# A change to a kernel

A Trainium2 kernel in raw Bass. Each change is traced through the code before it is run; then its result is given, and at the end why.

## The inputs

From the reference program:

~~~python
kernel_name = 'mk_seq_postln_d1_jaxref_r4_b829c3'
~~~

The reference program's inputs, by name, type and shape:

~~~text
L0_attn_x: float32 [8, 512, 256]
L0_attn_norm1_w: float32 [256]
L0_attn_norm1_b: float32 [256]
L0_attn_gate_w: float32 [256, 512]
L0_attn_gate_b: float32 [512]
L0_attn_state_w: float32 [256, 256]
L0_attn_state_b: float32 [256]
L0_attn_out_w: float32 [256, 256]
L0_attn_out_b: float32 [256]
L0_attn_norm2_w: float32 [256]
L0_attn_norm2_b: float32 [256]
L0_attn_mlp_w1: float32 [256, 1024]
L0_attn_mlp_b1: float32 [1024]
L0_attn_mlp_w2: float32 [1024, 256]
L0_attn_mlp_b2: float32 [256]
L0_ffn_ln_gamma: float32 [256]
L0_ffn_ln_beta: float32 [256]
L0_ffn_abel_w: float32 [256, 256]
L0_ffn_abel_b: float32 [256]
L0_ffn_moe_gate_w: float32 [256, 8]
L0_ffn_moe_gate_b: float32 [8]
L0_ffn_ew1: float32 [8, 256, 512]
L0_ffn_eb1: float32 [8, 512]
L0_ffn_ew2: float32 [8, 512, 256]
L0_ffn_eb2: float32 [8, 256]
L0_ffn_gens: float32 [3, 256, 256]
L0_ffn_gc_w: float32 [512, 1]
L0_ffn_gc_b: float32 [1]
~~~

## The kernel

This version passes the check below. Parts that the changes do not touch are left out, as marked.

~~~python
import concourse.bass as bass
from concourse import mybir
from contextlib import ExitStack
F32 = mybir.dt.float32
BF16 = mybir.dt.bfloat16
I32 = mybir.dt.int32
U32 = mybir.dt.uint32
ALU = mybir.AluOpType
ACT = mybir.ActivationFunctionType
AX = mybir.AxisListType
P = 128
BATCHES, TOKENS, D = 8, 512, 256
KC = D // P
TT = TOKENS // P
# ... lines 15 to 18 left out
FC = FE // P
# ... lines 20 to 23 left out
REGION = NTILES * P
HOME, FIRST = 2 * D, 2 * D + 2
# ... lines 26 to 32 stand in the diff
def split_product(nc, dst, lhs, rhs, terms, start=True, stop=True):
    n, last = 0, None
    total = 3 * terms
    for k in range(terms):
        for a, b in ((0, 0), (0, 1), (1, 0)):
            last = nc.tensor.matmul(dst, lhs(a, k), rhs(b, k), start=start and n == 0,
# ... lines 39 to 41 left out
GENS = 3
SQ_MAX = 20
R177 = 177.0 ** 0.5
C3 = 2.0 / 3.0
C1, C2 = C3 * (1 + R177) / 88, C3 * (1 + R177) / 352
C4 = (-271 + 29 * R177) / (315 * C3)
C5, C6 = 11 * (-1 + R177) / (1260 * C3), 11 * (-9 + R177) / (5040 * C3)
C7 = (89 - R177) / (5040 * C3 * C3)
CY2 = (857 - 58 * R177) / 630
def phase_a(nc, t, kept, scratch, added):
    (ident, gamma, beta, wdense, wtop, gate_part, tef, tile_expert, tile_row, nowhere, turnmat) = [kept[n] for n in (
        "ident", "gamma", "beta", "wdense", "wtop", "gate_part", "tef", "tile_expert", "tile_row", "nowhere", "turnmat")]
    ab_dram, abx_dram, zs_dram = scratch["abel"], scratch["abx"], scratch["zs"]
    ctx = ExitStack()
    with ctx:
        def sb(name, shape, dt=F32):
            return ctx.enter_context(nc.sbuf_tensor(name, shape, dt))
# ... lines 59 to 61 left out
        def sem(name):
            used.append(ctx.enter_context(nc.semaphore(name)))
            return used[-1]
        neg_half = sb("neg_half", [P, 2 * TT])
        eps_t = sb("eps_t", [P, TT])
        n1w, n1b = sb("n1w", [P, KC]), sb("n1b", [P, KC])
# ... lines 68 to 72 left out
        state_b_row = sb("state_b_row", [P, D])
        vectors = [(n1w, "n1w"), (n1b, "n1b"), (n2w, "n2w"), (n2b, "n2b"), (gate_b, "gate_b"),
# ... lines 75 to 82 left out
        weights = [(gate_w, "gate_w", KC, 2 * D), (state_w, "state_w", KC, D), (out_w, "out_w", KC, D),
# ... lines 84 to 87 left out
        mean_b = sb("mean_b", [P, 1])
# ... lines 89 to 101 left out
        x_in = sb("x_in", [P, 2, TT, D])
        x_ob = sb("x_ob", [P, TT, D])
        x_res = sb("x_res", [P, 2, TT, D])
        st1, mv1, rs1 = sb("st1", [P, TT, 6]), sb("mv1", [P, TT, 2]), sb("rs1", [P, TT])
# ... lines 106 to 108 left out
        z1 = sb("z1", [P, TT, D])
        xn = sb("xn", [P, KC, TOKENS])
        xn_s = sb("xn_s", [P, 2, KC, TOKENS], BF16)
# ... lines 112 to 127 left out
        MAT = GENS * KC * D
# ... lines 129 to 134 left out
        A, A2, U, L, X, aT = [shared[:, n * MAT:(n + 1) * MAT].rearrange("p (g k d) -> p g k d", g=GENS, k=KC)
                              for n in range(6)]
# ... lines 137 to 143 stand in the diff
        abx = staged[:, 0, TT * D:2 * TT * D].rearrange("p (t d) -> p t d", t=TT)
        z4T_s = staged[:, 1, TT * D:2 * TT * D].bitcast(BF16).rearrange("p (k n) -> p k n", k=2 * KC)
# ... lines 146 to 164 left out
        bank = [pb(f"bank{k}", [P, 512]) for k in range(8)]
        def token_pair(k):
            return bank[k][:, :].rearrange("p (t d) -> p t d", t=2)
        vec_in, w_head, w_tail = sem("vec_in"), sem("w_head"), sem("w_tail")
        w_in = [sem("w_in_even"), sem("w_in_odd")]
        mean_done, ident_done = sem("mean_done"), sem("ident_done")
        x_loaded = sem("x_loaded")
        st1_r, mv1_r, ve1_r, rs1_r, z1_r = [sem(n) for n in ("st1_r", "mv1_r", "ve1_r", "rs1_r", "z1_r")]
        st2_r, mv2_r, ve2_r, rs2_r, z2_r = [sem(n) for n in ("st2_r", "mv2_r", "ve2_r", "rs2_r", "z2_r")]
        st3_r, mv3_r, ve3_r, rs3_r, z4_r = [sem(n) for n in ("st3_r", "mv3_r", "ve3_r", "rs3_r", "z4_r")]
        zT_done, xn_r, xn_head, xn_tail = [sem(n) for n in ("zT_done", "xn_r", "xn_head", "xn_tail")]
        gate_done, g_r, xg_r, g_head, g_tail, gg_head, gg_tail = [sem(n) for n in (
            "gate_done", "g_r", "xg_r", "g_head", "g_tail", "gg_head", "gg_tail")]
        zz_done, az_r, rz_r, ez_r, lz_r, delta_r, decay_r = [sem(n) for n in (
            "zz_done", "az_r", "rz_r", "ez_r", "lz_r", "delta_r", "decay_r")]
# ... lines 180 to 194 left out
        lg_r, picked_r, rank_done, pos_r, first_r, home_r, seen_r, route_r = [sem(n) for n in (
            "lg_r", "picked_r", "rank_done", "pos_r", "first_r", "home_r", "seen_r", "route_r")]
# ... lines 197 to 202 stand in the diff
        LAST = BATCHES - 1
        LAG = 2
        def mat(k):
            return bank[k][:, :].rearrange("p (c d) -> p c d", c=KC)
        block = ctx.enter_context(nc.Block())
        @block.sync
        def _(sp):
            def load_x(i, par):
                wait(sp, z1_r, TT * (i - 1))
                sp.dma_start(x_in[:, par], t["x"][i].rearrange("(t p) d -> p t d", p=P)).then_inc(x_loaded, 16)
            def lay_biases(i, par):
                wait(sp, x1_r, 2 * i)
                sp.dma_start(x_ob[:, :, :], row4("out_b_row")).then_inc(ob_set, 16)
                wait(sp, v_r, 2 * (i - 1))
                sp.dma_start(x_res[:, par], row4("mlp_b2_row")).then_inc(b2_set, 16)
# ... lines 218 to 230 left out
                sp.dma_start(abx_dram[j].rearrange("(t p) d -> p t d", p=P), abx).then_inc(abx_stored, 16)
            sp.dma_start(A, t["gens"].rearrange("g (k p) n -> p g k n", p=P)).then_inc(gens_in, 16)
# ... lines 233 to 254 stand in the diff
                if i >= LAG:
                    turn_rows(i - LAG)
# ... lines 257 to 264 left out
        def _(pool):
            nc.gpsimd.memset(ident[:, :], 0.0).then_inc(ident_done, 1)
            nc.gpsimd.memset(neg_half[:, :], -0.5)
            nc.gpsimd.memset(eps_t[:, :], EPS).then_inc(ident_done, 1)
            pool.wait_ge(ident_done, 2)
            nc.gpsimd.affine_select(out=ident[:, :], in_=ident[:, :], compare_op=ALU.not_equal, fill=1.0,
                                    base=0, pattern=[[-1, P]], channel_multiplier=1).then_inc(ident_done, 1)
# ... lines 272 to 277 stand in the diff
            nc.gpsimd.memset(rows[:, :, :, HOME:ROW], 0.0)
            nc.gpsimd.memset(ones[:, :], 1.0).then_inc(const_r, 1)
# ... lines 280 to 283 left out
            for e in range(NE):
                nc.gpsimd.memset(ebase[:, e:e + 1], float(e * REGION // P)).then_inc(const_r, 1)
# ... lines 286 to 290 left out
            pool.wait_ge(fill_r, 1)
            nc.gpsimd.memset(fill[:, :, HOME:HOME + 2].bitcast(I32), NOWHERE).then_inc(fill_r, 1)
# ... lines 293 to 303 stand in the diff
                                        ve3[:, :, :].rearrange("p a t -> p (a t)"), neg_half[:, :], ALU.pow)\
                    .then_inc(rs3_r, 1)
            def add_x(i, par):
                src = t["x"][i].rearrange("(t p) d -> p t d", p=P)
                pool.wait_ge(ob_set, 16 * i + 16)
                nc.gpsimd.dma_start(x_ob[:, :, :], src, accum_op=ALU.add).then_inc(xob_r, 16)
                pool.wait_ge(b2_set, 16 * i + 16)
                nc.gpsimd.dma_start(x_res[:, par], src, accum_op=ALU.add).then_inc(xb2_r, 16)
            def add_x1(j, par):
                pool.wait_ge(x1_r, 2 * j + 2)
                pool.wait_ge(xb2_r, 16 * j + 16)
                nc.gpsimd.dma_start(x_res[:, par], x1[:, :, :], accum_op=ALU.add).then_inc(xres_r, 16)
            def send(j):
# ... lines 317 to 319 left out
                nc.gpsimd.iota(rows[:, j % 2, :, HOME:HOME + 2].bitcast(I32), [[P, TT], [0, 1]], base=j * TOKENS,
# ... lines 321 to 325 left out
                for r in range(2):
                    for n in range(TT):
                        nc.gpsimd.indirect_dma_start(
# ... lines 329 to 335 stand in the diff
                add_x(i, i % 2)
                if i < LAST:
                    rstd(mv1, ve1_r, rs1, rs1_r, mv1_r, i + 1)
                if i > 0:
                    rstd3(i - 1)
                rstd(mv2, ve2_r, rs2, rs2_r, mv2_r, i)
# ... lines 342 to 350 left out
        def _(act):
            def weight_heads(ns):
                for n in ns:
                    tile, _, k, width = weights[n]
                    act.wait_ge(w_in[n % 2], 16 * (n // 2) + 16)
                    nc.scalar.activation(tile[:, 0],
                                         staged[:, n % 2, 0:k * width].rearrange("p (k n) -> p k n", k=k),
                                         ACT.Copy).then_inc(w_head, 1)
# ... lines 359 to 390 stand in the diff
                    wait(act, g_tail if c < KC else gg_tail, i)
                    dst = g if c < KC else gg
                    nc.scalar.activation(dst[:, c % KC], bank[c][:, :], ACT.Silu,
                                         bias=gate_b[:, c:c + 1]).then_inc(g_r, 1)
                act.wait_ge(g_r, 4 * i + 4)
                wait(act, b_done, 2 * i)
                nc.scalar.activation(gg_s[:, 0], gg[:, :, :], ACT.Copy).then_inc(gg_head, 1)
            def norm2(j):
                for c in range(KC):
                    act.wait_ge(z2T_done, 2 * j + c + 1)
                    wait(act, xn2_tail, j)
                    nc.scalar.activation(xn2[:, c], bank[5 + c][:, :], ACT.Identity, bias=n2b[:, c:c + 1],
                                         scale=n2w[:, c:c + 1]).then_inc(xn2_r, 1)
            def magnitudes(i):
                act.wait_ge(zz_done, i + 1)
                wait(act, delta_r, i)
                nc.scalar.activation(az[:, :], bank[4][:, :], ACT.Abs, bias=mean_b[:, :]).then_inc(az_r, 1)
                nc.scalar.activation(rz[:, :], bank[4][:, :], ACT.Relu, bias=mean_b[:, :]).then_inc(rz_r, 1)
            def decays(i):
                nc.scalar.preload_act_table_set("natural_log_exp_and_others")
                act.wait_ge(az_r, i + 1)
                nc.scalar.activation(az[:, :], az[:, :], ACT.Exp, scale=-1.0).then_inc(ez_r, 1)
                act.wait_ge(ez_r, i + 1)
                nc.scalar.activation(az[:, :], az[:, :], ACT.Ln, bias=1.0).then_inc(lz_r, 1)
                act.wait_ge(delta_r, i + 1)
                wait(act, y_r, 2 * i)
                nc.scalar.activation(decay[:, :], delta[:, :], ACT.Exp, scale=-1.0).then_inc(decay_r, 1)
            def gelus(j, ks):
                for k in ks:
                    act.wait_ge(m_done, HC * j + k + 1)
                    wait(act, h_tail, HC * j + k + 1 - HR)
                    nc.scalar.activation(hf[:, k % HR], bank[5 + (2 + k) % 3][:, :], ACT.Gelu,
                                         bias=mlp_b1[:, k:k + 1]).then_inc(hf_r, 1)
                    act.wait_ge(hf_r, HC * j + k + 1)
                    nc.scalar.activation(h_s[:, 0, k], hf[:, k % HR], ACT.Copy).then_inc(h_head, 1)
            def us(i):
                for c in range(KC):
                    act.wait_ge(u_done, 2 * i + c + 1)
                    wait(act, q_r, 2 * i)
                    nc.scalar.activation(u[:, c], bank[c][:, :], ACT.Identity,
                                         bias=state_b[:, c:c + 1]).then_inc(u_r, 1)
            def y_heads(i):
                act.wait_ge(y_r, 2 * i + 2)
                wait(act, out_done, 2 * i)
                nc.scalar.activation(y_s[:, 0], y[:, :, :], ACT.Copy).then_inc(y_head, 1)
            def row_heads(j):
# ... lines 437 to 439 left out
                nc.scalar.activation(rows[:, j % 2, :, 0:D], z4[:, :, :], ACT.Copy).then_inc(rows_head, 1)
            def branch_gelus(j):
                wait(act, ab_stored[j % 2], 16 * (j // 2))
                wait(act, part_r, TT * (j - 1))
                wait(act, abx_r, TT * (j - 1))
# ... lines 445 to 457 stand in the diff
                    if i >= LAG:
# ... lines 459 to 469 stand in the diff
            gelus(LAST, range(0, HC // 2))
            branch_gelus(LAST - 1)
# ... lines 472 to 477 left out
        def _(dve):
# ... lines 479 to 485 left out
            def link(*ins):
                mark(*ins)
                after_mark()
            def absolute_rows(m, n):
                nc.vector.tensor_reduce(rows_sum[:, n], m.rearrange("p g k n -> p (g k) n"), AX.X, ALU.add,
# ... lines 491 to 502 stand in the diff
                    src = staged[:, n % 2, 0:k * width].rearrange("p (k n) -> p k n", k=k)
                    if name == "state_w":
                        dve.wait_ge(w_in[n % 2], 16 * (n // 2) + 16)
                        nc.vector.reduce_sum(mean_col[:, :], src, AX.X).then_inc(mean_done, 1)
                    dve.wait_ge(w_head, n + 1)
# ... lines 508 to 517 stand in the diff
            link(*[nc.vector.tensor_scalar(hits[:, n], thr[:, n], norm_all[:, n:n + 1], None, ALU.is_lt)
                   for n in range(2)])
            nc.vector.reduce_sum(hit[:, :], hits[:, :, :], AX.X).then_inc(sq_r, 1)
            dve.wait_ge(sq_r, 1)
# ... lines 522 to 552 stand in the diff
                                    1.0 / D, None, ALU.mult).then_inc(mean_done, 1)
            dve.wait_ge(mean_done, 4)
            nc.vector.tensor_copy(mean_w[:, 0], mean_full[:, :, :]).then_inc(mean_done, 1)
# ... lines 556 to 574 stand in the diff
                    nc.vector.scalar_tensor_tensor(tok_l[:, k], tok_f[:, k], gamma[:, k:k + 1], tok_h[:, k, 0:TW],
                                                   ALU.mult, ALU.subtract).then_inc(tok_r, 1)
# ... lines 577 to 580 left out
                nc.vector.tensor_tensor(tok_bf[:, :], tok_b[:, :], bank[5][0:1, 0:TW], ALU.add).then_inc(bias_r, 1)
# ... lines 582 to 584 left out
                nc.vector.tensor_tensor(tok_bl[:, :], tok_bf[:, :], bias2[0:1, 0:TW], ALU.subtract)\
                    .then_inc(bias_r, 1)
                dve.wait_ge(const_r, 4 + NE + 4)
                link(nc.vector.tensor_copy(iota8[:, :], iota8i[:, :]),
# ... lines 589 to 619 stand in the diff
                    dve.wait_ge(xob_r, 16 * j + 16)
                    wait(dve, xres_r, 16 * j)
# ... lines 622 to 624 left out
                stats(x1, st2, st2_r, mv2, mv2_r, j)
            def norm2_rows(j):
                wait(dve, z2T_done, 2 * j)
                dve.wait_ge(rs2_r, j + 1)
                normalise(z2, x1, mv2, rs2, z2_r)
            def norm2_split(j):
                dve.wait_ge(xn2_r, 2 * j + 2)
                wait(dve, m_done, HC * j)
                split(xn2_s, xn2[:, :, :], xn2_head, xn2_tail, j)
            def gates(i):
                dve.wait_ge(g_r, 4 * i + 2)
                nc.vector.tensor_tensor(g[:, :, :], g[:, :, :], xn[:, :, :], ALU.mult).then_inc(xg_r, 1)
                dve.wait_ge(xg_r, i + 1)
                wait(dve, u_done, 2 * i)
                split(g_s, g[:, :, :], g_head, g_tail, i)
            def gate_tails(i):
                dve.wait_ge(gg_head, i + 1)
                nc.vector.tensor_tensor(gg_s[:, 1], gg[:, :, :], gg_s[:, 0], ALU.subtract).then_inc(gg_tail, 1)
# ... lines 643 to 648 left out
            def gelu_tail(j, k):
                dve.wait_ge(h_head, HC * j + k + 1)
                nc.vector.tensor_tensor(h_s[:, 1, k], hf[:, k % HR], h_s[:, 0, k], ALU.subtract).then_inc(h_tail, 1)
            def scans(i):
                for c in range(KC):
                    dve.wait_ge(b_done, 2 * i + c + 1)
                    dve.wait_ge(u_r, 2 * i + c + 1)
                    nc.vector.scalar_tensor_tensor(q[:, c], bank[2 + c][:, :], state_b[:, c:c + 1], u[:, c],
                                                   ALU.add, ALU.mult).then_inc(q_r, 1)
                for c in range(KC):
                    dve.wait_ge(q_r, 2 * i + c + 1)
                    nc.vector.tensor_tensor(q[:, c], q[:, c], delta[:, :], ALU.mult).then_inc(dq_r, 1)
# ... lines 661 to 667 left out
                nc.vector.tensor_tensor(y_s[:, 1], y[:, :, :], y_s[:, 0], ALU.subtract).then_inc(y_tail, 1)
            def norm3(j, par):
# ... lines 670 to 680 left out
                nc.vector.tensor_scalar(ve3[:, 0], mv3[:, :, 1], 0.25, 0.25 * EPS, ALU.mult, ALU.add).then_inc(ve3_r, 1)
# ... lines 682 to 692 left out
            def logit_rows(j):
                for n in range(TT):
                    dve.wait_ge(gelu_r, TT * j + n + 1)
                    nc.vector.tensor_copy(logits[:, n], bank[n][:, D:TW]).then_inc(lg_r, 1)
                dve.wait_ge(lg_r, 2 * TT * j + TT)
                for n in range(TT):
                    nc.vector.tensor_tensor(logits[:, n], logits[:, n], bank[n][:, TW:TW + NE], ALU.add).then_inc(lg_r, 1)
# ... lines 700 to 741 left out
            def dots(j):
                wait(dve, part_r, TT * j)
                for n in range(TT):
                    dve.wait_ge(gelu_r, TT * j + n + 1)
                    nc.vector.scalar_tensor_tensor(scrap[:, n], abel[j % 2][:, n], 1.0, gc1_row[:, :], ALU.mult,
                                                   ALU.mult, accum_out=gate_part[:, j * TT + n:j * TT + n + 1])\
                        .then_inc(part_r, 1)
            def sums(j):
                wait(dve, abx_stored, 16 * j)
                for n in range(TT):
                    nc.vector.scalar_tensor_tensor(abx[:, n], v[:, n], rs3[:, 0, n:n + 1], abel[j % 2][:, n],
                                                   ALU.mult, ALU.add).then_inc(abx_r, 1)
            def routed(j, gj):
# ... lines 755 to 759 left out
                if j >= 0:
                    top_floats(j)
# ... lines 762 to 769 stand in the diff
                    row_tails(j)
                if i > 0:
                    norm2_split(i - 1)
                gates(i)
# ... lines 774 to 779 stand in the diff
                if j >= 0:
# ... lines 781 to 792 stand in the diff
                if i > 0:
# ... lines 794 to 846 left out
            link(nc.vector.tensor_scalar(nowhere[:, :, :], again[:, :, :], float(NOWHERE), None, ALU.mult))
# ... lines 848 to 850 left out
            link(nc.vector.tensor_scalar(wtop[:, 0], td[:, :], 1.0, None, ALU.add))
            link(nc.vector.reciprocal(wtop[:, 0], wtop[:, 0]))
            link(nc.vector.tensor_tensor(wtop[:, 1], td[:, :], wtop[:, 0], ALU.mult))
            link(nc.vector.tensor_tensor(wdense[:, :, :], oh[:, 0], over_e(wtop[:, 0]), ALU.mult),
                 nc.vector.tensor_tensor(wprod[:, :, :], oh[:, 1], over_e(wtop[:, 1]), ALU.mult))
            link(nc.vector.tensor_tensor(wdense[:, :, :], wdense[:, :, :], wprod[:, :, :], ALU.add))
        @block.tensor
        def _(pe):
            pe.wait_ge(ident_done, 3)
            def turn(src, banks, done):
                for c in range(KC):
                    for n in range(TT):
                        last = nc.tensor.transpose(bank[banks[c]][:, n * P:(n + 1) * P],
                                                   src[:, n, c * P:(c + 1) * P], ident[:, :])
                    last.then_inc(done, 1)
# ... lines 866 to 872 stand in the diff
                    if c >= KC:
                        wait(pe, x1_r, 2 * (i - 1) + c - KC + 1)
                    split_product(nc, bank[c][:, :], lambda s, k: gate_w[:, s, k, c * P:(c + 1) * P],
                                  lambda s, k: xn_s[:, s, k], KC).then_inc(gate_done, 1)
            def step_size(i):
# ... lines 878 to 880 left out
                split_product(nc, bank[4][:, :], lambda s, k: mean_w[:, s, k], lambda s, k: xn_s[:, s, k], KC)\
                    .then_inc(zz_done, 1)
            def turn2(j):
# ... lines 884 to 888 left out
                turn(z2, (5, 6), z2T_done)
# ... lines 890 to 970 left out
            def turn_mat(src, b, done):
                for m in range(KC):
                    for k in range(KC):
                        last = nc.tensor.transpose(mat(b)[:, k, m * P:(m + 1) * P], src[:, m, k * P:(k + 1) * P],
                                                   ident[:, :])
                last.then_inc(done, 1)
            def product(lhsT, rhs, b, done):
                for m in range(KC):
                    for k in range(KC):
# ... lines 980 to 986 stand in the diff
                    else:
                        pe.wait_ge(mat_r, n - GENS + s + 1)
# ... lines 989 to 1022 stand in the diff
                        branch(j, i)
                    mlp_up(i - 1, range(HC // 2, HC))
                states(i)
                if i > 0:
# ... lines 1027 to 1036 stand in the diff
            branch(LAST - 1, BATCHES)
            mlp_up(LAST, range(HC // 2, HC))
# ... lines 1039 to 1045 left out
            nc.tensor.matmul(bank[5][:, 0:NE], ones[:, :], seen[:, BATCHES % 2, :], start=True, stop=True)\
# ... lines 1047 to 1050 left out
def moe(nc, t, scratch, added, out):
    keep = ExitStack()
    with keep:
# ... lines 1054 to 1063 left out
        turnmat = ksb("turnmat", [P, KC, D])
# ... lines 1065 to 1071 left out
        neg_half = ksb("neg_half_b", [P, TT])
        eps_t = ksb("eps_t_b", [P, TT])
# ... lines 1074 to 1076 left out
def prepare(nc, t, kept):
    (ident, w1_s, w2_s, eb1, eb2r, eb2, gamma, beta, gc2_row, gc_b, neg_half, eps_t, turnmat) = [kept[n] for n in (
        "ident", "w1_s", "w2_s", "eb1", "eb2r", "eb2", "gamma", "beta", "gc2_row", "gc_b", "neg_half", "eps_t",
        "turnmat")]
    ctx = ExitStack()
    with ctx:
        def sb(name, shape, dt=F32):
            return ctx.enter_context(nc.sbuf_tensor(name, shape, dt))
        def pb(name, shape, dt=F32):
            return ctx.enter_context(nc.psum_tensor(name, shape, dt))
        def sem(name):
            return ctx.enter_context(nc.semaphore(name))
        bank = [pb(f"pbank{k}", [P, 512]) for k in range(8)]
# ... lines 1090 to 1093 left out
        vec_in = sem("p_vec_in")
# ... lines 1095 to 1100 left out
        vectors = [(eb1, "eb1"), (eb2, "eb2"), (gc2_row, "gc2_row"), (gc_b, "gc_b")]
# ... lines 1102 to 1106 left out
        def _(sp):
            def load_w1(e, par):
                wait(sp, w1_tail, KC * (e - 1))
                wait(sp, eb1_done, e - 1)
                sp.dma_start(w1_f[:, par].rearrange("p (k n) -> p k n", k=KC),
                             t["ew1"][e].rearrange("(k p) n -> p k n", p=P)).then_inc(w1_in[par], 16)
# ... lines 1113 to 1118 left out
            for tile, name in vectors:
                sp.dma_start(tile[:, :], t[name]).then_inc(vec_in, 16)
            sp.dma_start(eb2t[:, :, :], t["eb2t"].rearrange("(k p) n -> p k n", p=P)).then_inc(vec_in, 16)
# ... lines 1122 to 1125 left out
        def _(pool):
# ... lines 1127 to 1129 left out
        def _(act):
            def w1_heads(experts):
                for e in experts:
                    act.wait_ge(w1_in[e % 2], 16 * (e // 2) + 16)
                    for k in range(KC):
                        at = slice(e * (KC * FE) + k * FE, e * (KC * FE) + (k + 1) * FE)
                        nc.scalar.activation(w1_s[:, 0, at], w1_f[:, e % 2, k * FE:(k + 1) * FE], ACT.Copy,
                                             scale=gamma[:, k:k + 1]).then_inc(w1_head, 1)
# ... lines 1138 to 1145 left out
        def _(dve):
# ... lines 1147 to 1171 left out
        def _(pe):
# ... lines 1173 to 1198 left out
def experts(nc, kept, zs_dram, ys_dram):
# ... lines 1200 to 1202 left out
    with ctx:
        def sb(name, shape, dt=F32):
            return ctx.enter_context(nc.sbuf_tensor(name, shape, dt))
        def pb(name, shape, dt=F32):
            return ctx.enter_context(nc.psum_tensor(name, shape, dt))
        def sem(name):
            return ctx.enter_context(nc.semaphore(name))
# ... lines 1210 to 1235 left out
        def _(sp):
# ... lines 1237 to 1245 left out
        def _(pool):
# ... lines 1247 to 1259 left out
        def _(act):
            def gelus(q, k):
                par = k % 2
                e = act.value_load(tile_expert[0:1, bass.ds(q, 1)], min_val=0, max_val=NE - 1)
                for c in range(FC):
# ... lines 1265 to 1267 left out
                    nc.scalar.activation(hf[:, par, c], up_bank[par][c // 2][:, c % 2], ACT.Gelu,
                                         bias=eb1[:, bass.ds(e * FC + c, 1)]).then_inc(hf_r, 1)
            def results(q, k):
                par = k % 2
# ... lines 1272 to 1283 left out
        def _(dve):
# ... lines 1285 to 1298 left out
            def split_hidden(q, k):
                par = k % 2
# ... lines 1301 to 1313 left out
        def _(pe):
            def up(q, r, e):
                par = r % 2
# ... lines 1317 to 1325 left out
            def down(q, r, e):
                par = r % 2
# ... lines 1328 to 1341 left out
def combine(nc, kept, ab_dram, abx_dram, ys_dram, out):
    ident, eb2r, gc2_row, gc_b, neg_half, eps_t, wdense, wtop, gate_part = [kept[n] for n in (
# ... lines 1344 to 1346 left out
    with ctx:
        def sb(name, shape, dt=F32):
            return ctx.enter_context(nc.sbuf_tensor(name, shape, dt))
        def pb(name, shape, dt=F32):
            return ctx.enter_context(nc.psum_tensor(name, shape, dt))
        def sem(name):
            return ctx.enter_context(nc.semaphore(name))
# ... lines 1354 to 1363 left out
        st, mv, rs = sb("st_c", [P, TT, 6]), sb("mv_c", [P, 2, TT, 2]), sb("rs_c", [P, 2, TT])
# ... lines 1365 to 1397 left out
            def rstd(b):
                pool.wait_ge(mv_r, TT * b + TT)
                wait(pool, res_r, TT * (b - 1))
                nc.gpsimd.tensor_tensor(rs[:, b % 2], mv[:, b % 2, :, 1], eps_t[:, :], ALU.add).then_inc(ve_r, 1)
                pool.wait_ge(ve_r, b + 1)
                nc.gpsimd.tensor_tensor(rs[:, b % 2], rs[:, b % 2], neg_half[:, :], ALU.pow).then_inc(rs_r, 1)
# ... lines 1404 to 1420 left out
            def gates(b):
                act.wait_ge(sum_r, b + 1)
                nc.scalar.activation(gate[:, b % 2], s2[:, b % 2], ACT.Sigmoid, bias=gc_b[:, :]).then_inc(gate_r, 1)
# ... lines 1424 to 1441 left out
            def turn(b):
                wait(pe, wdT_r, b - 1)
                for n in range(TT):
                    last = nc.tensor.transpose(wdT_bank[b % 2][0:NE, n * P:(n + 1) * P], wdense[:, b * TT + n, :],
                                               ident[:, :])
                last.then_inc(wdT_done, 1)
# ... lines 1448 to 1514 left out
def kernel(**inputs):
# ... lines 1516 to 1524 left out
    L, F = "L0_attn_", "L0_ffn_"
# ... lines 1526 to 1555 left out
~~~

## The check

Each version is built for the chip and then run in the instruction-level simulator with its race detector on. The run must end, and the outputs must be finite and agree with the reference within bounds. A version can fail by a data race, a semaphore race, a deadlock, NaN or inf, wrong values, a read of memory that it has not written, or a refusal by the build. The simulator fills memory that was never written with NaN and refuses most reads of bytes that still belong to an earlier tile.

## Change 1, to the kernel above

~~~diff
--- before.py
+++ after.py
@@ -26,7 +26,6 @@
 ROW = 2 * D + 16
 TW = D + NE
 NOWHERE = 1 << 20
-WEIGHTS_AT = ((0, 1), (2, 3), (4,))
 def wait(eng, sem, value):
     if not isinstance(value, int) or value > 0:
         eng.wait_ge(sem, value)
@@ -137,7 +136,10 @@
         thr = sb("thr", [P, 2, SQ_MAX - 1])
         rows_sum, hits = sb("rows_sum", [P, 2, GENS * KC]), sb("hits", [P, 2, SQ_MAX - 1])
         norm, norm_all = sb("norm", [P, 2]), sb("norm_all", [P, 2])
-        hit, sq_f, sq_i = sb("hit", [P, 2]), sb("sq_f", [P, 3]), sb("sq_i", [P, 3], I32)
+        hit, sq_f, sq_i = sb("hit", [P, 2]), sb("sq_f", [P, 4]), sb("sq_i", [P, 4], I32)
+        coef, scaled = sb("coef", [P, 5]), sb("scaled", [P, 5])
+        COEFS = (C2 / C1, C1 / C3, C7 * C3 / C5, CY2, C3 * C5)
+        T2, QX = (C6 - C7 * C3) / (C7 * C3), C4 * C3 / CY2
         rows = sb("rows", [P, 2, TT, ROW], BF16)
         scrap = sb("scrap", [P, TT, D])
         abel = [staged[:, k, 0:TT * D].rearrange("p (t d) -> p t d", t=TT) for k in range(2)]
@@ -197,6 +199,7 @@
         gap_r, gap_exp, cnt_done = sem("gap_r"), sem("gap_exp"), sem("cnt_done")
         gens_in, thr_r, norm_r, all_norm, sq_r, mat_r, turned, aT_r, prod_done = [sem(n) for n in (
             "gens_in", "thr_r", "norm_r", "all_norm", "sq_r", "mat_r", "turned", "aT_r", "prod_done")]
+        coef_r, rhs_r = sem("coef_r"), sem("rhs_r")
         pair_turned, pair_r, pair_done, turnmat_r = [sem(n) for n in (
             "pair_turned", "pair_r", "pair_done", "turnmat_r")]
         fill_r, zs_filled = sem("fill_r"), sem("zs_filled")
@@ -233,22 +236,31 @@
             load_x(0, 0)
             for tile, name in vectors:
                 sp.dma_start(tile[:, :], t[name]).then_inc(vec_in, 16)
-            for n, (_, name, k, width) in enumerate(weights):
+            def load_weight(n):
+                _, name, k, width = weights[n]
                 wait(sp, w_tail, n - 1)
                 sp.dma_start(staged[:, n % 2, 0:k * width].rearrange("p (k n) -> p k n", k=k),
                              t[name].rearrange("(k p) n -> p k n", p=P)).then_inc(w_in[n % 2], 16)
+            load_weight(0)
+            load_weight(1)
             sp.dma_start(tok_f[:, :, 0:D], t["abel_w"].rearrange("(k p) n -> p k n", p=P)).then_inc(tok_in, 16)
             sp.dma_start(tok_f[:, :, D:TW], t["mgw"].rearrange("(k p) n -> p k n", p=P)).then_inc(tok_in, 16)
             sp.dma_start(tok_b[:, 0:D], t["abel_b"][0:1, :]).then_inc(tok_in, 16)
             sp.dma_start(tok_b[:, D:TW], t["mgb"][0:1, :]).then_inc(tok_in, 16)
+            load_weight(2)
+            lay_biases(0, 0)
+            load_x(1, 1)
             sp.wait_ge(fill_r, 2)
             for e in range(NE):
                 sp.dma_start(zs_dram[e * REGION:e * REGION + SLOT, :].rearrange("(s p) d -> p s d", p=P),
                              fill[:, :, :]).then_inc(zs_filled, 16)
+            load_weight(3)
+            load_weight(4)
             for i in range(BATCHES):
-                lay_biases(i, i % 2)
-                if i < LAST:
-                    load_x(i + 1, 1 - i % 2)
+                if i > 0:
+                    lay_biases(i, i % 2)
+                    if i < LAST:
+                        load_x(i + 1, 1 - i % 2)
                 if i == 0:
                     sp.wait_ge(bias_r, 3)
                     sp.dma_start(bias2[1:2, 0:TW], tok_bl[:, :]).then_inc(bias_set, 16)
@@ -272,6 +284,14 @@
             for k in range(SQ_MAX - 1):
                 nc.gpsimd.memset(thr[:, 0, k:k + 1], float(2 ** (k + 1))).then_inc(thr_r, 1)
                 nc.gpsimd.memset(thr[:, 1, k:k + 1], float(4 ** k)).then_inc(thr_r, 1)
+            for k, c in enumerate(COEFS):
+                nc.gpsimd.memset(coef[:, k:k + 1], float(c)).then_inc(coef_r, 1)
+            def rstd(mv, ve_r, rs, rs_r, mv_r, b):
+                pool.wait_ge(mv_r, TT * b + TT)
+                nc.gpsimd.tensor_tensor(rs[:, :], mv[:, :, 1], eps_t[:, :], ALU.add).then_inc(ve_r, 1)
+                pool.wait_ge(ve_r, b + 1)
+                nc.gpsimd.tensor_tensor(rs[:, :], rs[:, :], neg_half[:, 0:TT], ALU.pow).then_inc(rs_r, 1)
+            rstd(mv1, ve1_r, rs1, rs1_r, mv1_r, 0)
             pool.wait_ge(norm_r, 4)
             nc.gpsimd.partition_all_reduce(norm_all[:, :], norm[:, :], P, bass.bass_isa.ReduceOp.max)\
                 .then_inc(all_norm, 1)
@@ -293,11 +313,6 @@
             pool.wait_ge(const_r, 2)
             nc.gpsimd.affine_select(out=tri[:, :], in_=tri[:, :], compare_op=ALU.is_gt, fill=0.0,
                                     base=0, pattern=[[1, P]], channel_multiplier=-1).then_inc(const_r, 1)
-            def rstd(mv, ve_r, rs, rs_r, mv_r, b):
-                pool.wait_ge(mv_r, TT * b + TT)
-                nc.gpsimd.tensor_tensor(rs[:, :], mv[:, :, 1], eps_t[:, :], ALU.add).then_inc(ve_r, 1)
-                pool.wait_ge(ve_r, b + 1)
-                nc.gpsimd.tensor_tensor(rs[:, :], rs[:, :], neg_half[:, 0:TT], ALU.pow).then_inc(rs_r, 1)
             def rstd3(j):
                 pool.wait_ge(ve3_r, 2 * j + 2)
                 nc.gpsimd.tensor_tensor(rs3[:, :, :].rearrange("p a t -> p (a t)"),
@@ -329,7 +344,6 @@
                             out=zs_dram[:, :],
                             out_offset=bass.IndirectOffsetOnAxis(ap=pos[:, r, j * TT + n:j * TT + n + 1], axis=0),
                             in_=rows[:, j % 2, n, :], in_offset=None).then_inc(sent[j % 2], 16)
-            rstd(mv1, ve1_r, rs1, rs1_r, mv1_r, 0)
             for i in range(BATCHES):
                 if i > 0:
                     add_x1(i - 1, 1 - i % 2)
@@ -359,32 +373,35 @@
             def turned_copy(n, s):
                 act.wait_ge(turned, n + 1)
                 nc.scalar.activation(aT[:, s], mat(s), ACT.Copy).then_inc(aT_r, 1)
-            for r in range(3):
-                weight_heads(WEIGHTS_AT[r])
+            def norm1(i):
+                for c in range(KC):
+                    act.wait_ge(zT_done, 2 * i + c + 1)
+                    wait(act, xg_r, i)
+                    wait(act, xn_tail, i)
+                    nc.scalar.activation(xn[:, c], bank[6 + c if i == 0 else c][:, :], ACT.Identity,
+                                         bias=n1b[:, c:c + 1], scale=n1w[:, c:c + 1]).then_inc(xn_r, 1)
+            def pair_copy(n):
+                act.wait_ge(pair_turned, n + 1)
+                nc.scalar.activation(aT[:, n], mat(6), ACT.Copy).then_inc(pair_r, 1)
+            for s in range(GENS):
+                turned_copy(s, s)
+            weight_heads((0, 1))
+            for r in (1, 2):
                 for s in range(GENS):
                     turned_copy(r * GENS + s, s)
-            act.wait_ge(sq_r, 5)
+            weight_heads((2,))
+            act.wait_ge(vec_in, 16 * len(vectors))
+            norm1(0)
+            act.wait_ge(sq_r, 6)
             squarings = act.value_load(sq_i[0:1, 0:1], min_val=1, max_val=SQ_MAX)
             with act.Fori(0, squarings) as k:
                 for s in range(GENS):
                     turned_copy(k * GENS + (3 * GENS + s), s)
-            for n in range(GENS - 1):
-                act.wait_ge(pair_turned, n + 1)
-                nc.scalar.activation(aT[:, n], mat(n), ACT.Copy).then_inc(pair_r, 1)
-            act.wait_ge(vec_in, 16 * len(vectors))
-            act.wait_ge(mean_done, 5)
             def token_weights():
                 act.wait_ge(tok_in, 64)
                 for k in range(KC):
                     nc.scalar.activation(tok_h[:, k, 0:TW], tok_f[:, k], ACT.Copy, scale=gamma[:, k:k + 1])\
                         .then_inc(tok_head, 1)
-            def norm1(i):
-                for c in range(KC):
-                    act.wait_ge(zT_done, 2 * i + c + 1)
-                    wait(act, xg_r, i)
-                    wait(act, xn_tail, i)
-                    nc.scalar.activation(xn[:, c], bank[c][:, :], ACT.Identity, bias=n1b[:, c:c + 1],
-                                         scale=n1w[:, c:c + 1]).then_inc(xn_r, 1)
             def silus(i):
                 for c in range(2 * KC):
                     act.wait_ge(gate_done, 4 * i + c + 1)
@@ -445,13 +462,14 @@
                 for n in range(TT):
                     act.wait_ge(ab_done, TT * j + n + 1)
                     nc.scalar.activation(abel[j % 2][:, n], bank[n][:, 0:D], ACT.Gelu).then_inc(gelu_r, 1)
-            norm1(0)
             for i in range(BATCHES):
                 silus(i)
                 if i >= LAG:
                     row_heads(i - LAG)
                 if i > 0:
                     norm2(i - 1)
+                if i == 0:
+                    act.wait_ge(mean_done, 2)
                 magnitudes(i)
                 if i > 0:
                     gelus(i - 1, range(0, HC // 2))
@@ -459,11 +477,17 @@
                         branch_gelus(i - LAG)
                     gelus(i - 1, range(HC // 2, HC))
                 else:
+                    pair_copy(0)
                     token_weights()
+                    weight_heads((3,))
                 decays(i)
                 us(i)
+                if i == 0:
+                    pair_copy(1)
                 if i < LAST:
                     norm1(i + 1)
+                if i == 0:
+                    weight_heads((4,))
                 y_heads(i)
             row_heads(LAST - 1)
             norm2(LAST)
@@ -491,12 +515,6 @@
                                         apply_absolute_value=True).then_inc(norm_r, 1)
                 dve.wait_ge(norm_r, 2 * n + 1)
                 nc.vector.reduce_max(norm[:, n:n + 1], rows_sum[:, n], AX.X).then_inc(norm_r, 1)
-            dve.wait_ge(gens_in, 16)
-            absolute_rows(A, 0)
-            dve.wait_ge(vec_in, 16 * len(vectors))
-            nc.vector.reduce_sum(mean_b[:, :], state_b_row[:, :], AX.X).then_inc(mean_done, 1)
-            dve.wait_ge(mean_done, 1)
-            nc.vector.tensor_scalar(mean_b[:, :], mean_b[:, :], 1.0 / D, None, ALU.mult).then_inc(mean_done, 1)
             def weight_tails(ns):
                 for n in ns:
                     tile, name, k, width = weights[n]
@@ -508,10 +526,46 @@
                     nc.vector.tensor_tensor(tile[:, 1], src, tile[:, 0], ALU.subtract).then_inc(w_tail, 1)
             def stt(dst, x, c, z):
                 return nc.vector.scalar_tensor_tensor(dst, x, c, z, ALU.mult, ALU.add)
-            weight_tails(WEIGHTS_AT[0])
-            for s in range(GENS):
+            def stats(src, st, st_r, mv, mv_r, b):
+                for n in range(TT):
+                    nc.vector.bn_stats(st[:, n], src[:, n]).then_inc(st_r, 1)
+                dve.wait_ge(st_r, TT * b + TT)
+                for n in range(TT):
+                    nc.vector.bn_aggr(mv[:, n], st[:, n]).then_inc(mv_r, 1)
+            def normalise(dst, src, mv, rs, done):
+                for n in range(TT):
+                    nc.vector.tensor_scalar(dst[:, n], src[:, n], mv[:, n, 0:1], rs[:, n:n + 1],
+                                            ALU.subtract, ALU.mult).then_inc(done, 1)
+            def split(dst, src, head, tail, b):
+                nc.vector.tensor_copy(dst[:, 0], src).then_inc(head, 1)
+                dve.wait_ge(head, b + 1)
+                nc.vector.tensor_tensor(dst[:, 1], src, dst[:, 0], ALU.subtract).then_inc(tail, 1)
+            def norm1_stats(i, par):
+                dve.wait_ge(x_loaded, 16 * i + 16)
+                wait(dve, rs1_r, i)
+                stats(x_in[:, par], st1, st1_r, mv1, mv1_r, i)
+            def norm1_rows(i, par):
+                wait(dve, zT_done, 2 * i)
+                dve.wait_ge(rs1_r, i + 1)
+                normalise(z1, x_in[:, par], mv1, rs1, z1_r)
+            def norm1(i, par):
+                norm1_stats(i, par)
+                norm1_rows(i, par)
+            def norm1_split(i):
+                dve.wait_ge(xn_r, 2 * i + 2)
+                wait(dve, zz_done, i)
+                split(xn_s, xn[:, :, :], xn_head, xn_tail, i)
+            def square_copy(s):
                 dve.wait_ge(prod_done, s + 1)
-                link(nc.vector.tensor_copy(A2[:, s], mat(3 + s)))
+                nc.vector.tensor_copy(A2[:, s], mat(3 + s)).then_inc(mat_r, 1)
+            dve.wait_ge(gens_in, 16)
+            absolute_rows(A, 0)
+            norm1_stats(0, 0)
+            square_copy(0)
+            norm1_rows(0, 0)
+            square_copy(1)
+            square_copy(2)
+            dve.wait_ge(mat_r, GENS)
             absolute_rows(A2, 1)
             dve.wait_ge(thr_r, 2 * (SQ_MAX - 1))
             dve.wait_ge(all_norm, 1)
@@ -522,31 +576,45 @@
             nc.vector.scalar_tensor_tensor(sq_f[:, 0:1], hit[:, 1:2], 1.0, hit[:, 0:1], ALU.add, ALU.max)\
                 .then_inc(sq_r, 1)
             dve.wait_ge(sq_r, 2)
-            for n in range(2):
+            for n in range(3):
                 nc.vector.tensor_scalar(sq_f[:, n + 1:n + 2], sq_f[:, 0:1], -float((n + 1) * 2 ** 23),
                                         float(127 * 2 ** 23), ALU.mult, ALU.add).then_inc(sq_r, 1)
-            dve.wait_ge(sq_r, 4)
+            dve.wait_ge(sq_r, 5)
             nc.vector.tensor_copy(sq_i[:, :], sq_f[:, :]).then_inc(sq_r, 1)
-            dve.wait_ge(sq_r, 5)
+            dve.wait_ge(sq_r, 6)
+            dve.wait_ge(coef_r, len(COEFS))
+            scale = sq_i[:, 1:2].bitcast(F32)
+            link(nc.vector.tensor_scalar(scaled[:, 0:4], coef[:, 0:4], scale, None, ALU.mult),
+                 nc.vector.tensor_scalar(scaled[:, 4:5], coef[:, 4:5], sq_i[:, 3:4].bitcast(F32), None, ALU.mult))
             for s in range(GENS):
-                link(nc.vector.tensor_scalar(A[:, s], A[:, s], sq_i[:, 1:2].bitcast(F32), None, ALU.mult),
-                     nc.vector.tensor_scalar(A2[:, s], A2[:, s], sq_i[:, 2:3].bitcast(F32), None, ALU.mult))
-                link(nc.vector.tensor_scalar(U[:, s], A[:, s], C1, None, ALU.mult))
-                stt(U[:, s], A2[:, s], C2, U[:, s]).then_inc(mat_r, 1)
-            weight_tails(WEIGHTS_AT[1])
+                stt(U[:, s], A2[:, s], scaled[:, 0:1], A[:, s]).then_inc(rhs_r, 1)
+            weight_tails((0,))
             for s in range(GENS):
                 dve.wait_ge(prod_done, GENS + s + 1)
-                link(stt(L[:, s], A2[:, s], C3, mat(3 + s)),
-                     nc.vector.tensor_scalar(U[:, s], A[:, s], C5, None, ALU.mult))
-                link(stt(U[:, s], A2[:, s], C6 - C7 * C3, U[:, s]))
-                stt(U[:, s], L[:, s], C7, U[:, s]).then_inc(mat_r, 1)
-            weight_tails(WEIGHTS_AT[2])
+                stt(L[:, s], mat(3 + s), scaled[:, 1:2], A2[:, s]).then_inc(mat_r, 1)
+                dve.wait_ge(mat_r, GENS + s + 1)
+                link(stt(U[:, s], A2[:, s], T2, L[:, s]))
+                stt(U[:, s], U[:, s], scaled[:, 2:3], A[:, s]).then_inc(rhs_r, 1)
             for s in range(GENS):
-                link(stt(X[:, s], A2[:, s], CY2, A[:, s]))
-                link(stt(X[:, s], L[:, s], C4, X[:, s]))
+                link(stt(X[:, s], L[:, s], QX, A2[:, s]))
+                link(stt(X[:, s], X[:, s], scaled[:, 3:4], A[:, s]))
+                link(nc.vector.tensor_scalar(X[:, s], X[:, s], scale, None, ALU.mult))
             for s in range(GENS):
                 dve.wait_ge(prod_done, 2 * GENS + s + 1)
-                nc.vector.tensor_tensor(X[:, s], X[:, s], mat(3 + s), ALU.add).then_inc(mat_r, 1)
+                stt(X[:, s], mat(3 + s), scaled[:, 4:5], X[:, s]).then_inc(mat_r, 1)
+            norm1_split(0)
+            squarings = dve.value_load(sq_i[0:1, 0:1], min_val=1, max_val=SQ_MAX)
+            with dve.Fori(0, squarings) as k:
+                for s in range(GENS):
+                    dve.wait_ge(prod_done, k * GENS + (3 * GENS + s + 1))
+                    stt(X[:, s], X[:, s], 2.0, mat(3 + s)).then_inc(mat_r, 1)
+            dve.wait_ge(mat_r, squarings * GENS + 3 * GENS)
+            link(nc.vector.tensor_tensor(L[:, 0], X[:, 0], X[:, 1], ALU.add))
+            dve.wait_ge(vec_in, 16 * len(vectors))
+            nc.vector.reduce_sum(mean_b[:, :], state_b_row[:, :], AX.X).then_inc(mean_done, 1)
+            dve.wait_ge(mean_done, 1)
+            nc.vector.tensor_scalar(mean_b[:, :], mean_b[:, :], 1.0 / D, None, ALU.mult).then_inc(mean_done, 1)
+            weight_tails((1,))
             dve.wait_ge(mean_done, 3)
             nc.vector.tensor_scalar(mean_full[:, :, :],
                                     mean_col[:, :].rearrange("p (k a) -> p k a", a=1).to_broadcast([P, KC, P]),
@@ -556,19 +624,15 @@
             dve.wait_ge(mean_done, 5)
             nc.vector.tensor_tensor(mean_w[:, 1], mean_full[:, :, :], mean_w[:, 0], ALU.subtract)\
                 .then_inc(mean_done, 1)
-            squarings = dve.value_load(sq_i[0:1, 0:1], min_val=1, max_val=SQ_MAX)
-            with dve.Fori(0, squarings) as k:
-                for s in range(GENS):
-                    dve.wait_ge(prod_done, k * GENS + (3 * GENS + s + 1))
-                    stt(X[:, s], X[:, s], 2.0, mat(3 + s)).then_inc(mat_r, 1)
-            dve.wait_ge(mat_r, squarings * GENS + 3 * GENS)
-            link(nc.vector.tensor_tensor(L[:, 0], X[:, 0], X[:, 1], ALU.add))
-            dve.wait_ge(pair_done, 1)
-            link(nc.vector.tensor_tensor(L[:, 0], L[:, 0], mat(3 + 0), ALU.add))
-            dve.sem_inc(turnmat_r, 1)
-            link(nc.vector.tensor_tensor(L[:, 1], L[:, 0], X[:, 2], ALU.add))
-            dve.wait_ge(pair_done, 2)
-            nc.vector.tensor_tensor(turnmat[:, :, :], L[:, 1], mat(3 + 1), ALU.add).then_inc(turnmat_r, 1)
+            weight_tails((2,))
+            def pair_sum():
+                dve.wait_ge(pair_done, 1)
+                link(nc.vector.tensor_tensor(L[:, 0], L[:, 0], mat(7), ALU.add))
+                dve.sem_inc(turnmat_r, 1)
+                link(nc.vector.tensor_tensor(L[:, 1], L[:, 0], X[:, 2], ALU.add))
+            def turn_matrix():
+                dve.wait_ge(pair_done, 2)
+                nc.vector.tensor_tensor(turnmat[:, :, :], L[:, 1], mat(7), ALU.add).then_inc(turnmat_r, 1)
             def token_weights():
                 for k in range(KC):
                     dve.wait_ge(tok_head, k + 1)
@@ -589,31 +653,6 @@
                      nc.vector.tensor_copy(iota16[:, :], iota16i[:, :]),
                      nc.vector.tensor_copy(iotaq[:, :], iotaqi[:, :]),
                      nc.vector.tensor_copy(iotap[:, :], iotapi[:, :]))
-            def stats(src, st, st_r, mv, mv_r, b):
-                for n in range(TT):
-                    nc.vector.bn_stats(st[:, n], src[:, n]).then_inc(st_r, 1)
-                dve.wait_ge(st_r, TT * b + TT)
-                for n in range(TT):
-                    nc.vector.bn_aggr(mv[:, n], st[:, n]).then_inc(mv_r, 1)
-            def normalise(dst, src, mv, rs, done):
-                for n in range(TT):
-                    nc.vector.tensor_scalar(dst[:, n], src[:, n], mv[:, n, 0:1], rs[:, n:n + 1],
-                                            ALU.subtract, ALU.mult).then_inc(done, 1)
-            def split(dst, src, head, tail, b):
-                nc.vector.tensor_copy(dst[:, 0], src).then_inc(head, 1)
-                dve.wait_ge(head, b + 1)
-                nc.vector.tensor_tensor(dst[:, 1], src, dst[:, 0], ALU.subtract).then_inc(tail, 1)
-            def norm1(i, par):
-                dve.wait_ge(x_loaded, 16 * i + 16)
-                wait(dve, rs1_r, i)
-                stats(x_in[:, par], st1, st1_r, mv1, mv1_r, i)
-                wait(dve, zT_done, 2 * i)
-                dve.wait_ge(rs1_r, i + 1)
-                normalise(z1, x_in[:, par], mv1, rs1, z1_r)
-            def norm1_split(i):
-                dve.wait_ge(xn_r, 2 * i + 2)
-                wait(dve, zz_done, i)
-                split(xn_s, xn[:, :, :], xn_head, xn_tail, i)
             def norm2(j):
                 for h in range(2):
                     dve.wait_ge(out_done, 2 * j + h + 1)
@@ -762,8 +801,6 @@
                     one_hots(j)
                     dots(j)
                     picks(j)
-            norm1(0, 0)
-            norm1_split(0)
             for i in range(BATCHES):
                 j = i - LAG
                 if j >= 0:
@@ -774,6 +811,8 @@
                 gate_tails(i)
                 if i > 0:
                     routed(j, i - 1)
+                else:
+                    pair_sum()
                 deltas(i)
                 if i < LAST:
                     norm1(i + 1, 1 - i % 2)
@@ -781,12 +820,17 @@
                     sums(j)
                 if i == 0:
                     token_weights()
+                    weight_tails((3,))
                 scans(i)
+                if i == 0:
+                    turn_matrix()
                 if j >= 0:
                     places(j)
                     count_on(j)
                 if i < LAST:
                     norm1_split(i + 1)
+                if i == 0:
+                    weight_tails((4,))
                 if i > 0:
                     norm3(i - 1, 1 - i % 2)
                 norm2(i)
@@ -866,7 +910,7 @@
             def turn1(i):
                 pe.wait_ge(z1_r, TT * i + TT)
                 wait(pe, u_r, 2 * i)
-                turn(z1, (0, 1), zT_done)
+                turn(z1, (6, 7) if i == 0 else (0, 1), zT_done)
             def gates(i):
                 pe.wait_ge(xn_tail, i + 1)
                 for c in range(2 * KC):
@@ -980,7 +1024,7 @@
                         last = nc.tensor.matmul(mat(b)[:, m], lhsT[:, k, m * P:(m + 1) * P], rhs[:, k],
                                                 start=k == 0, stop=k == KC - 1)
                 last.then_inc(done, 1)
-            def exponential_round(n, lhs, rhs):
+            def exponential_round(n, lhs, rhs, paired=False):
                 for s in range(GENS):
                     if isinstance(n, int) and n == 0:
                         pe.wait_ge(gens_in, 16)
@@ -989,34 +1033,47 @@
                     turn_mat(lhs[:, s], s, turned)
                 for s in range(GENS):
                     pe.wait_ge(aT_r, n + s + 1)
+                    if paired:
+                        pe.wait_ge(rhs_r, n - GENS + s + 1)
                     product(aT[:, s], rhs[:, s], GENS + s, prod_done)
-            for r, (lhs, rhs) in enumerate(((A, A), (A2, U), (L, U))):
-                exponential_round(r * GENS, lhs, rhs)
-            pe.wait_ge(sq_r, 5)
+            def first_pair():
+                pe.wait_ge(mat_r, squarings * GENS + 3 * GENS)
+                turn_mat(X[:, 0], 6, pair_turned)
+            def first_product():
+                pe.wait_ge(pair_r, 1)
+                product(aT[:, 0], X[:, 1], 7, pair_done)
+            def second_pair():
+                pe.wait_ge(turnmat_r, 1)
+                turn_mat(L[:, 0], 6, pair_turned)
+            def second_product():
+                pe.wait_ge(pair_r, 2)
+                product(aT[:, 1], X[:, 2], 7, pair_done)
+            exponential_round(0, A, A)
+            exponential_round(GENS, A2, U, True)
+            exponential_round(2 * GENS, L, U, True)
+            turn1(0)
+            pe.wait_ge(sq_r, 6)
             squarings = pe.value_load(sq_i[0:1, 0:1], min_val=1, max_val=SQ_MAX)
             with pe.Fori(0, squarings) as k:
                 exponential_round(k * GENS + 3 * GENS, X, X)
-            pe.wait_ge(mat_r, squarings * GENS + 3 * GENS)
-            turn_mat(X[:, 0], 0, pair_turned)
-            pe.wait_ge(pair_r, 1)
-            product(aT[:, 0], X[:, 1], GENS, pair_done)
-            pe.wait_ge(turnmat_r, 1)
-            turn_mat(L[:, 0], 1, pair_turned)
-            pe.wait_ge(pair_r, 2)
-            product(aT[:, 1], X[:, 2], GENS + 1, pair_done)
-            turn1(0)
             for i in range(BATCHES):
                 j = i - LAG
                 if i == 0:
+                    pe.wait_ge(w_tail, 1)
+                gates(i)
+                if i == 0:
+                    pe.wait_ge(mean_done, 6)
+                if i == 1:
                     pe.wait_ge(turnmat_r, 2)
                     pe.wait_ge(w_tail, len(weights))
-                    pe.wait_ge(mean_done, 6)
-                gates(i)
                 if i > 0:
                     turn2(i - 1)
                 step_size(i)
                 if i == 0:
+                    first_pair()
                     token_bias()
+                    first_product()
+                    pe.wait_ge(w_tail, 2)
                 else:
                     mlp_up(i - 1, range(0, HC // 2))
                     if j >= 0:
@@ -1027,10 +1084,15 @@
                     mlp_down(i - 1, (0,))
                 if j >= 0:
                     ranks(j)
+                if i == 0:
+                    second_pair()
                 if i < LAST:
                     turn1(i + 1)
                 if i > 0:
                     mlp_down(i - 1, (1,))
+                else:
+                    second_product()
+                    pe.wait_ge(w_tail, 3)
                 project(i)
             turn2(LAST)
             mlp_up(LAST, range(0, HC // 2))
~~~

### Trace

1. The diff in order.
- `WEIGHTS_AT` goes. `sq_f`, `sq_i` widen to 4; `coef`, `scaled` `[P, 5]` and `COEFS`, `T2`, `QX` arrive; semaphores `coef_r`, `rhs_r` arrive.
- SP: loads become `load_weight(n)`, with 3 and 4 after the zs fill; `lay_biases(0, 0)` and `load_x(1, 1)` move up.
- Pool: coefficient memsets; `rstd` for batch 0 moves ahead of the all-reduce.
- ACT: weight heads are spread out; `norm1(0)` reads banks 6 and 7 before the squarings; the pair copies (bank 6) move into batch 0.
- DVE: `norm1` splits into stats and rows, done early; the exponential's algebra changes; `norm1_split(0)` precedes the squarings; `pair_sum`, `turn_matrix` (bank 7) and weight tails 3 and 4 move into batch 0.
- PE: `turn1(0)` goes to banks 6 and 7; pairing moves into batch 0; the waits before `gates(0)` change.

2. Algebra. With c = 2^-s, the old U is C1·c·(A + (C2/C1)·c·A2), which is C1·c times the new U. The old L is C3·c²·(A2 + (C1/C3)·c·product), matching `scaled[:, 1:2]`. The second U is C5·c·(A + (C7·C3/C5)·c·(L + T2·A2)), matching `T2` and `scaled[:, 2:3]`. The last product carries C3·C5·c³; `sq_i[:, 3:4]` comes from n=2, so its bits are (127−3s)·2^23, or 2^-3s. X = c·(A + CY2·c·(A2 + QX·L)) agrees as well. The values are right if the ordering is.

3. New operands. `stt(L[:, s], mat(3 + s), scaled[:, 1:2], A2[:, s])` has one PSUM tensor, and its fp32 pointer scalar is in SBUF; the Trainium skill's PSUM page allows one PSUM tensor input to VectorE. `coef` is written by Pool under `coef_r`, and DVE waits `len(COEFS)` = 5. `scaled` is followed by `link`. Both are defined before their reads.

4. Counts. `sq_r`: hit 1, maximum 2, three scalings 5, copy 6; all three engines wait 6. `mat_r`: 3 from A2, 6 from L, 9 from X, then 3 per squaring. PE round 3 wants s+1, round 6 wants 4+s, round 9 wants 7+s. `rhs_r` gives 3, then 6; round 3 wants s+1 and round 6 wants 4+s. U is rewritten only after `prod_done` 4+s, so PE has finished reading it.

5. Does the start deadlock? DVE `norm1_rows(0, 0)` needs `rs1_r` 1; Pool's moved `rstd` needs only `mv1_r` 4, and precedes the `norm_r` 4 wait. `load_weight(2)` wants `w_tail` 1, from `weight_tails((0,))`, which needs `w_head` 1; ACT issues heads 0 and 1 after copies 0 to 2, and SP has already loaded them. ACT `norm1(0)` wants `zT_done`, issued by PE before the squarings; DVE `norm1_split(0)` then finds `xn_r` 2. The chain advances.

6. `mean_done` runs mean_b 1 and 2, mean_col 3, mean_full 4, head 5, tail 6. ACT waits 2 and PE 6; all increments are DVE's, in order. `x_loaded`: `load_x(1, 1)` follows `w_tail` 1, which follows DVE's wait for 16, so the two loads cannot mix their counts there.

7. Does batch 0 deadlock? PE runs first_pair, `token_bias`, first_product; ACT `pair_copy(0)` follows `magnitudes(0)`, whose `zz_done` precedes first_pair. DVE `pair_sum` gets `pair_done` 1, then `deltas(0)`, then `norm1(1)`. ACT `pair_copy(1)` needs second_pair, which needs `turnmat_r` 1 from `pair_sum`. `turn1(1)` precedes second_product, and `norm1(1)` on DVE precedes `scans(0)`. `token_bias` is left out; its visible result is added to `tok_b`, and no printed line makes it wait for later work. No printed cycle appears.

8. Banks 6 and 7. `turn1(0)` fills them while the rounds use 0 to 5. First_pair rewrites bank 6 after `xn_tail` 1, which implies ACT's reads ended. Second_pair waits `turnmat_r` 1, after `pair_r` 1. Second_product on bank 7 needs `pair_r` 2, which follows DVE's linked read. Before `mlp_up(0)` uses bank 7, `turnmat_r` 2 is waited for at i == 1. These close.

9. Banks 0 to 5 at the squaring/batch boundary. Previously PE waited `mat_r, squarings * GENS + 3 * GENS`, then `turnmat_r` 2, before `gates(0)`. Both left that place. Does another wait cover them? Banks 0 to 2 hold transposes read by ACT; PE's `aT_r` wait before each product covers those reads. Banks 3 to 5 hold products read by DVE: `stt(X[:, s], X[:, s], 2.0, mat(3 + s)).then_inc(mat_r, 1)`.

10. Take one squaring. PE waits `mat_r` 7, 8, 9 and turns X; then it makes products into banks 3, 4, 5, raising `prod_done` to 10, 11, 12. These products wait only `aT_r` 10, 11, 12, as `paired` is False. DVE reads bank 3 after `prod_done` 10 and raises `mat_r` to 10. PE leaves the loop and executes `pe.wait_ge(w_tail, 1)`, met before the second round, then `pe.wait_ge(xn_tail, i + 1)`, which is 1 and met by `norm1_split(0)`, placed on DVE before its `Fori`. Neither says anything about `mat_r` 10.

11. `gates(0)` then loops c = 0 to 3 into `bank[c]`. At c = 2, 3 the wait is `x1_r, 2 * (i - 1) + c - KC + 1`, that is −1 and 0, which `wait` skips. So c = 3 writes all 512 columns of bank 3 while DVE's read of `mat(3)` has no completion that PE has observed. With more squarings, the final round has the same gap; the in-loop `mat_r` waits cover only the previous round.

12. Could an indirect path close it? ACT's last copies depend on PE's transposes and so on the previous round's `mat_r`, not on DVE's last read. `gates` has no wait on `silus`. Two products and three 6-matmul groups come between, so DVE will usually be finished; that is elapsed time, with no semaphore. The Trainium skill's PSUM page requires guarding by bank and quadrant across engines, since hardware does not arbitrate.

13. Neighbouring banks. Bank 4 is written by `step_size` after `mean_done` 6, which follows DVE's `mat_r` total wait. Bank 5 is used by `token_bias` after first_pair's full `mat_r` wait. Bank 3 alone is exposed.

14. Aliases of `shared` stand in lines left out, so they are not judged. Algebra, counts and queue order hold. The forecast is that the race detector reports PE's batch-0 gate write of bank 3 against DVE's last squaring read of it, which no semaphore orders; the remaining doubt is that the two are far apart in time.

Verdict before the run: it fails with a data race (chance of passing: 17 in 100).

### Result

The version failed with a data race.

~~~text
PsumBankConflict: PSUM bank conflict (core 0): PE WRITE(bank3) and the earlier DVE READ(bank3) both use PSUM bank 3, partitions 0-31, and nothing orders them: the earlier instruction is DVE instruction #66 and engine PE is only synchronized with DVE instructions through #65.
Prior Instruction I-1668 : DVE TensorScalarPtr wait:S[prod_done]>=R[DVE_tmp_1665] out=[dt.float32@shared_set+6144:[[9216, 128], [1, 512]]] in=[dt.float32@shared_set+6144:[[9216, 128], [1, 512]], 2, dt.float32@bank3_set:[[512, 128], [1, 512]]] op0=AluOpType.mult reverse0=False op1=AluOpType.add reverse1=False apply_transpose=False is_tensor_scalar_addr=False is_scalar_tensor_tensor=True is_tensor_tensor_scan=False negate_second_output=False  update:S[mat_r]++1
Current Instruction I-3464 :  PE Matmult out=[dt.float32@bank3_set:[[512, 128], [1, 512]]] in=[dt.bfloat16@xn_s_set:[[2048, 128], [1, 512]], dt.bfloat16@gate_w_set+384:[[2048, 128], [1, 128]]] start_tensor_calc=True stop_tensor_calc=False tile_size=(128, 128) tile_position=(0, 0) 
~~~

## Trying a fix

Step 11 found this fault. The PE WRITE(bank3) is the `c = 3` gate of batch 0; DVE instruction #66 is the read of `mat(3)` in `stt(X[:, s], X[:, s], 2.0, mat(3 + s))`. PE knows DVE only through #65, so it needs the final `mat_r` count before `gates(0)`.

~~~diff
--- before.py
+++ after.py
@@ -1061,4 +1061,5 @@
                 if i == 0:
                     pe.wait_ge(w_tail, 1)
+                    pe.wait_ge(mat_r, squarings * GENS + 3 * GENS)
                 gates(i)
                 if i == 0:
~~~

DVE raises `mat_r` to `squarings * GENS + 3 * GENS` only after its last squaring has read banks 3 to 5, and every product it needs is queued on PE before the new wait, so no cycle arises. `first_pair` repeats the same count harmlessly. The remaining risk is a second fault behind this one, most likely in the left-out aliases of `shared` now that pairing overlaps batch 0. Chance of passing: 77 in 100.

The patched version passed the check.

The run confirms that the `mat_r` wait before `gates(0)` cures the race, and no second fault showed; the patched version was not run on a chip. It orders slightly more than bank 3 needs. "needs the final `mat_r` count" is too strong: `squarings * GENS + 2 * GENS + 1` before `c = 3` covers that read. The first three gate groups lose their freedom to overlap those last reads.

## Why change 1 failed

A bank and quadrant that another engine reads may be rewritten only after an observed completion of that read. In the kernel before the change, the full `mat_r` wait, and then `turnmat_r` 2, stood before `gates(0)`.

The result on a chip could be wrong: the PSUM page of the Trainium skill says hardware does not arbitrate an overlapping TensorE write and VectorE read of one bank and quadrant. No run shows whether the two would overlap there.

The trace in hindsight. The forecast of the trace was right, and steps 9 to 11 decided it.

Step 10 has one slip: `w_tail` 1 "met before the second round". DVE issues `weight_tails((0,))` after the work that raises `rhs_r` to 3, and the PE's second round needs only `rhs_r` 1 to 3, so the tail is assured only by the third round, through `mat_r` 4. The finding does not depend on it.

Step 7 rested partly on the unprinted `token_bias`, and step 14 left the `shared` aliases open; the pass of the patched version settles both for the simulator.

To carry over. When a wait moves together with the work that it used to precede, check every buffer, in PSUM or SBUF, that the waiting engine touches between the old and the new place, and find what still orders that access after another engine's last conflicting access to it.
